# A change to a kernel

A Trainium2 kernel in raw Bass. Each change is traced through the code before it is run; then its result is given, and at the end why.

## The inputs

From the reference program:

~~~python
kernel_name = 'mk_adaln_d2_jaxref_r8_0219d5'
~~~

The reference program's inputs, by name, type and shape:

~~~text
L0_attn_x: float32 [8, 512, 128]
L0_attn_norm1_g: float32 [128]
L0_attn_norm1_b: float32 [128]
L0_attn_qkv_w: float32 [384, 128]
L0_attn_proj_w: float32 [128, 128]
L0_attn_proj_b: float32 [128]
L0_attn_norm2_g: float32 [128]
L0_attn_norm2_b: float32 [128]
L0_attn_fc1_w: float32 [512, 128]
L0_attn_fc1_b: float32 [512]
L0_attn_fc2_w: float32 [128, 512]
L0_attn_fc2_b: float32 [128]
L0_ffn_Wg: float32 [8, 128, 512]
L0_ffn_Wu: float32 [8, 128, 512]
L0_ffn_Wd: float32 [8, 512, 128]
L0_c: float32 [8, 128]
L0_wmod: float32 [128, 768]
L1_attn_Wqkv: float32 [128, 384]
L1_attn_Wout: float32 [128, 128]
L1_attn_head_scales: float32 [8]
L1_attn_head_dirs: float32 [8, 3]
L1_ffn_Wq: float32 [16, 64, 128]
L1_ffn_Wk: float32 [16, 64, 128]
L1_ffn_Wv: float32 [8, 64, 128]
L1_ffn_Ws: float32 [16, 8, 128]
L1_ffn_Wd: float32 [16, 8, 128]
L1_ffn_Wo: float32 [8, 128, 64]
L1_c: float32 [8, 128]
L1_wmod: float32 [128, 768]
~~~

## The kernel

This version passes the check below. Parts that the changes do not touch are left out, as marked.

~~~python
from contextlib import ExitStack
import concourse.bass as bass
from concourse import mybir
F32 = mybir.dt.float32
F32R = mybir.dt.float32r
BF16 = mybir.dt.bfloat16
ALU = mybir.AluOpType
ACT = mybir.ActivationFunctionType
X_AXIS = mybir.AxisListType.X
P = 128
NB = 8
T = 512
NT = T // P
H0, D0 = 16, 8
NJ = 4
NE = 8
H1, D1 = 8, 16
HS, DS = 16, 64
NP = HS // 2
NQ = 8
GROUP = 4
NG = HS // GROUP
TG = 8
OGN = P // TG
HALF = OGN // 2
NBACK = HS // 2 // NJ
QUERIES_AT = (8, 11)
BACK_AT = (13, 5)
MIXED_AT = (9, 10)
RESULT_AT = 12
BUILD_BEFORE = 4
HEAD1_SHARE, FINISH_SHARE = 0.35, 1.6
NPROD = 3
EPS_LN, EPS_ATTN = 1e-5, 1e-6
BIG = 3.0e38
MASKED = -1.0e30
SA0, CA0, GA0, SB0, CB0, GB0, SA1, CA1, GA1, SB1, CB1, GB1 = range(12)
LNS = 6
# ... lines 39 to 41 left out
MARKS = {"load": 1, "attn0": 24, "moe_in": 3, "experts": NE * NJ, "attn1": E1 + 6, "gates": 13,
         "values": NQ * NT + 1}
VALUES_V = [n for n in range(NQ * NT) if n % 4 == 3]
LAST_VALUES_V = [n for n in range(NQ * NT) if n % 2]
def values_v(b):
    return LAST_VALUES_V if isinstance(b[0], int) and sum(b) == NB - 1 else VALUES_V
def by_pool(n, by_v):
    return n - by_vector(n, by_v)
def by_vector(n, by_v):
    return sum(m < n for m in by_v)
def head_steps():
    steps = [("queries", 0), ("queries", 1)]
    for m in range(N2):
        i, h = m // HS, m % HS
        if i < NT - 1 and h in QUERIES_AT:
            steps.append(("queries", 2 * (i + 1) + QUERIES_AT.index(h)))
        if h == BACK_AT[0]:
            steps.append(("back", 2 * i))
        if i >= 1 and h == BACK_AT[1]:
            steps.append(("back", 2 * i - 1))
        if i >= 1 and h in MIXED_AT:
            steps.append(("mixed", 2 * (i - 1) + MIXED_AT.index(h)))
        if i >= 1 and h == RESULT_AT:
            steps.append(("result", i - 1))
        steps.append(("head", m))
    end = len(steps)
    steps += [("rest", 0)] * 5 + [("back", 2 * NT - 1)] + [("rest", 0)] * 4
    steps += [("mixed", 2 * (NT - 1)), ("mixed", 2 * NT - 1), ("rest", 0), ("result", NT - 1)]
    return steps, end
HEAD_STEPS, FINISH_AT = head_steps()
STEP_AT = {step: k for k, step in enumerate(HEAD_STEPS) if step[0] != "rest"}
TURN = [sum(kind != "rest" for kind, _ in HEAD_STEPS[:k + 1]) for k in range(len(HEAD_STEPS))]
NTURNS = TURN[-1]
COPIED = [sum(kind not in ("rest", "result", "back") for kind, _ in HEAD_STEPS[:k + 1]) for k in range(len(HEAD_STEPS))]
NCOPIED = COPIED[-1]
BUILD_AT = {STEP_AT["mixed", 2 * i] - BUILD_BEFORE: i for i in range(NT)}
MARKS["begin"] = BEGIN = 2
MARKS["heads"] = FINISH_AT - BEGIN
CLOSE_AT = STEP_AT["mixed", 2 * (NT - 1)]
MARKS["finish"] = (CLOSE_AT - FINISH_AT + 1) // 2
MARKS["close"] = len(HEAD_STEPS) + 1 - CLOSE_AT
CLOSE_BEHIND, BEGIN_BEHIND = 4, 28
def weight(name, m):
    return HEAD1_SHARE if name == "attn1" and A1 < m <= E1 else FINISH_SHARE if name == "finish" else 1
def mark_of(k):
    return k + 1 if k < BEGIN else k + 1 - BEGIN if k < FINISH_AT else (k - FINISH_AT) // 2 + 1 if k < CLOSE_AT else k + 1 - CLOSE_AT
def step_of(k):
    return (*HEAD_STEPS[k], TURN[k]) if 0 <= k < len(HEAD_STEPS) else ("rest", 0, 0)
def build(nc, a, row_table, out):
    ctx = ExitStack()
    with ctx:
        def sb(name, shape, dt=F32):
            return ctx.enter_context(nc.sbuf_tensor(name, shape, dt))
        def sem(name, per=0):
            s = ctx.enter_context(nc.semaphore(name))
            return s, per
# ... lines 98 to 127 left out
        HQ = HS // NQ
# ... lines 129 to 140 left out
        def part(at, shape):
            n = 1
            for x in shape:
                n *= x
            names = "abcd"[:len(shape)]
            v = arena[:, at:at + n]
            return v if len(shape) == 1 else v.rearrange(f"p ({' '.join(names)}) -> p {' '.join(names)}", **dict(zip(names, shape)))
# ... lines 148 to 192 left out
        mixv = sb("mixv", [P, NT, HS, NE])
        masko = sb("masko", [P, NT, HS, NE])
        maskR = sb("maskR", [P, NT * OGN, NE])
        pv = sb("pv", [P, 2, NE * DS])
        prod = sb("prod", [P, NPROD, HS * NE * DS // NQ])
        vals = sb("vals", [P, NT, HS, DS])
        keys = sb("keys", [P, HS, T], F32R)
        q_high = sb("q_high", [P, 3, HS // 2, P], F32R)
        q_low = sb("q_low", [P, 3, HS // 2, P], F32R)
        nmax = sb("nmax", [P, 2])
        pr = sb("pr", [P, 2, T])
        prT = sb("prT", [P, 3, T])
        oaT = sb("oaT", [P, NP, P])
        den = sb("den", [P, 2, HS])
        rden = sb("rden", [P, 2, HS // 2])
# ... lines 208 to 212 left out
        mask_rows = nc.dram_tensor("mask_rows", (NT * P, HS * NE), F32, kind="Internal").ap()
        out_rows = nc.dram_tensor("out_rows", (NT, P, HS * DS), F32, kind="Internal").ap()
        bank = [ctx.enter_context(nc.psum_tensor(f"bank{i}", [P, T], F32)) for i in range(8)]
        F0, F1, F2, F3, S0, S1, TB, OB = bank
        def tiles(t):
            return t[:, :].rearrange("p (i c) -> p i c", i=NT)
        def wait(eng, s, b, k):
            number, offset = b
            k += offset * s[1]
            assert isinstance(number, int) or s[1] + k > 0, (s[0], offset, k)
            if not (isinstance(number, int) and number * s[1] + k <= 0):
                eng.wait_ge(s[0], number * s[1] + k)
# ... lines 225 to 305 left out
        pv_ps = sem("pv_ps", NT)
        pv_r = sem("pv_r", NT)
        vprod_r = sem("vprod_r", by_pool(NQ * NT, VALUES_V))
        vprod_v = sem("vprod_v", len(VALUES_V))
        vals_r = sem("vals_r", NQ * NT)
        k_ps = sem("k_ps", NP)
        kh_r = sem("kh_r", HS)
        ks_r = sem("ks_r", NP)
        ql_r = sem("ql_r", 2 * NT)
        q_both = sem("q_both", 2 * NT)
        s_ps = sem("s_ps", NTURNS)
        s_out = sem("s_out", NCOPIED)
        nmax_r = sem("nmax_r", N2)
        p_T = sem("p_T", N2)
        pT_r = sem("pT_r", N2)
        hdB_r = sem("hdB_r", 1)
# ... lines 322 to 328 left out
        on_r = sem("on_r", 2 * NT)
# ... lines 330 to 332 left out
        xout_r = sem("xout_r", NT)
# ... lines 334 to 375 left out
        NTURN = len(turns)
        def schedule(stages, work):
            running = {}
            def marks_of(parts):
                return [(name, b, m) for name, b, *some in parts for m in (some[0] if some else range(1, MARKS[name] + 1))]
            def run(name, b, m):
                if name in stages:
                    if m == 1:
                        running[name] = [stages[name](b), 0]
                    stage = running[name]
                    while stage[1] < m:
                        stage[1] = next(stage[0], 10 ** 6)
            for main, beside in work:
                main, beside = marks_of(main), marks_of(beside)
                total = sum(weight(name, m) for name, _, m in beside)
                done = before = 0
                for n, mark in enumerate(main, 1):
                    run(*mark)
                    while done < len(beside) and (before * len(main) < n * total or n == len(main)):
                        before += weight(beside[done][0], beside[done][2])
                        run(*beside[done])
                        done += 1
        FRONT_A = ("load", "attn0", "moe_in")
        FRONT_B = ("attn1", "gates")
        def program(eng, stages):
            def of(names, b, offset=0):
                return [(name, (b, offset)) for name in names]
            def after_heads(b, offset=0):
                return [("finish", (b, offset)), ("values", (b, offset + 1), range(1, CLOSE_BEHIND + 1)), ("close", (b, offset)),
                        ("values", (b, offset + 1), range(CLOSE_BEHIND + 1, BEGIN_BEHIND + 1)), ("begin", (b, offset + 1)),
                        ("values", (b, offset + 1), range(BEGIN_BEHIND + 1, MARKS["values"] + 1))]
# ... lines 407 to 411 left out
                eng.reg_mov(second, b)
                c = eng.snap(second, min_val=1, max_val=NB - 2)
                schedule(stages, [(of(("experts",), c, 1), after_heads(c, -1))])
            last = NB - 1
            schedule(stages, [(of(("heads",), last - 1), of(FRONT_B, last)),
                              (after_heads(last, -1), []), (of(("heads", "finish", "close"), last), [])])
        def queries_of(bank_k, odd):
            return bank_k[DS * odd:DS * odd + DS, :].rearrange("p (a t) -> p a t", a=4)
        def own_half(part, j, odd):
            return part[DS * odd:DS * odd + DS, j % 3, :, :].rearrange("p (a o) t -> p a o t", o=2)[:, :, odd, :]
        def other_half(part, j, odd):
            return part[DS - DS * odd:2 * DS - DS * odd, j % 3, :, :].rearrange("p (a o) t -> p a o t", o=2)[:, :, odd, :]
        def value_piece(n):
            i, q = n // NQ, n % NQ
            return (prod[:, n % NPROD, :].rearrange("p (h d e) -> p h d e", h=HQ, e=NE),
                    pv[:, i % 2, :].rearrange("p (e d) -> p d e", e=NE).unsqueeze(1).to_broadcast([P, HQ, DS, NE]),
                    mixv[:, i, HQ * q:HQ * q + HQ, :].unsqueeze(2).to_broadcast([P, HQ, DS, NE]))
        @block.sync
        def _(sp):
# ... lines 431 to 446 left out
            def expert(b, e):
                wait(sp, down_ps, b, NJ * (e - 1) if e >= 2 else 0)
                sp.dma_start(Wg[:, e % 2, :], a["L0_ffn_Wg"][e, :, :]).then_inc(experts_in[e % 2][0], 16)
                sp.dma_start(Wu[:, e % 2, :], a["L0_ffn_Wu"][e, :, :]).then_inc(experts_in[e % 2][0], 16)
                sp.dma_start(Wd[:, e % 2, :, :], a["L0_ffn_Wd"][e, :, :].rearrange("(j p) c -> p j c", p=P)).then_inc(experts_in[e % 2][0], 16)
            def experts(b):
                for e in range(2, NE):
                    yield NJ * (e - 1) + 2
                    expert(b, e)
                yield MARKS["experts"]
            def load(b):
                wait(sp, x3_r, b, 0)
                sp.dma_start(xin[:, :, :], a["L0_attn_x"][bass.ds(b[0] + b[1], 1), :, :].rearrange("o (i p) c -> p (o i) c", p=P)).then_inc(x_in[0], 16)
                if isinstance(b[0], int) and sum(b) == 0:
                    sp.wait_ge(table_out[0], 16)
                sp.dma_start(rows0[:, :, :].rearrange("p m c -> p (m c)"), row_table[bass.ds(b[0] + b[1], 1), 0:3 * P].to_broadcast([P, 3 * P])).then_inc(x_in[0], 16)
                wait(sp, WoutG_r, b, 0)
                sp.dma_start(rows1a[:, :], row_table[bass.ds(b[0] + b[1], 1), 3 * P:4 * P].to_broadcast([P, P])).then_inc(rows1a_in[0], 16)
                expert(b, 0)
                expert(b, 1)
                yield 1
            def values(b):
                wait(sp, masko_r, b, 1)
                sp.dma_start(mask_rows.rearrange("(i p) c -> p i c", p=P), masko[:, :, :, :].rearrange("p i h e -> p i (h e)")).then_inc(mask_out[0], 16)
                yield CLOSE_BEHIND
                wait(sp, mask_out, b, 16)
                sp.dma_start(maskR[:, :, :], mask_rows.rearrange("(n t) (h e) -> (t h) n e", t=TG, e=NE)).then_inc(mask_in[0], 16)
                yield NQ * NT // 2
                wait(sp, xout_r, b, 0)
                sp.dma_start(rows1b[:, :], row_table[bass.ds(b[0] + b[1], 1), 4 * P:5 * P].to_broadcast([P, P])).then_inc(rows1b_in[0], 16)
                yield MARKS["values"]
            def head_rows(b, i):
                wait(sp, on_r, b, 2 * (i + 1))
                sp.dma_start(out_rows[i, :, :], on[:, :, :].rearrange("p h d -> p (h d)")).then_inc(on_out[0], 16)
                wait(sp, on_out, b, 16 * (i + 1))
                sp.dma_start(onR[:, :, :], out_rows[i, :, :].rearrange("(g t) (h d) -> (t h) g d", t=TG, d=DS)).then_inc(onR_in[0], 16)
            def heads(b):
                for i in range(NT - 1):
                    yield mark_of(STEP_AT["back", 2 * i + 1] + 1)
                    head_rows(b, i)
                yield MARKS["heads"]
            def finish(b):
                yield MARKS["finish"] - 1
                head_rows(b, NT - 1)
                yield MARKS["finish"]
            def close(b):
                yield MARKS["close"] - 1
                wait(sp, xout_r, b, NT)
                sp.dma_start(out[bass.ds(b[0] + b[1], 1), :, :].rearrange("o (i p) c -> p (o i) c", p=P), xout[:, :, :]).then_inc(stored[0], 16)
                yield MARKS["close"]
# ... lines 497 to 518 left out
            def cut(tile, n, size, inner, k):
                view = tile.rearrange("p (n s) -> p n s", n=n)
                g.affine_select(out=view, in_=view, compare_op=ALU.is_ge, fill=0.0, base=0,
                                pattern=[[-size, n], [0, inner]], channel_multiplier=1).then_inc(const_g[0], 1)
                g.wait_ge(const_g[0], k)
                g.affine_select(out=view, in_=view, compare_op=ALU.is_ge, fill=0.0, base=size - 1,
                                pattern=[[size, n], [0, inner]], channel_multiplier=-1).then_inc(const_g[0], 1)
# ... lines 526 to 532 left out
            def rstd_of(b, n):
                wait(g, ln_eps, b, n + 1)
                g.tensor_tensor(rstd[:, :], vareps[:, :], minus_half[:, :], ALU.pow).then_inc(ln_rstd[0], 1)
            def attn0(b):
                rstd_of(b, 0)
                yield 1
                rstd_of(b, 1)
                yield 14
                rstd_of(b, 2)
                wait(g, x2_r, b, 1)
                g.tensor_tensor(x2g, x2[:, :, :], rows0[:, 2:3, :].to_broadcast([P, NT, P]), ALU.mult).then_inc(x2g_r[0], 1)
                wait(g, x2g_r, b, 1)
                wait(g, x_in, b, 32)
                g.tensor_tensor(xg[:, :, :], x2g, xin[:, :, :], ALU.add).then_inc(xg_r[0], 1)
                yield 24
            def moe_in(b):
                rstd_of(b, 3)
                yield 3
# ... lines 551 to 582 left out
            def values(b):
                wait(g, mix_g, b, 3)
                for n in range(NQ * NT):
                    if n not in values_v(b):
                        wait(g, pv_r, b, n // NQ + 1)
                        if n >= NPROD:
                            wait(g, vals_r, b, n - NPROD + 1)
                        g.tensor_tensor(*value_piece(n), ALU.mult).then_inc(vprod_r[0], 1)
                    yield n + 1
            def heads(b):
                wait(g, rows1b_in, b, 16)
                g.tensor_tensor(WoG[:, :, :], WoT[:, :, :], rows1b[0:DS, :].unsqueeze(1).to_broadcast([DS, NE, P]), ALU.mult).then_inc(WoG_r[0], 1)
                yield MARKS["heads"]
# ... lines 596 to 598 left out
        def _(pe):
            def transposes(dst, src, src_tiles=NT):
                for i in range(src_tiles):
                    last = pe.transpose(dst[:, i * P:(i + 1) * P], src(i), ident[:, :])
                return last
# ... lines 604 to 629 left out
            def ln_turn(b, n, dst):
                wait(pe, ln_n, b, n + 1)
                transposes(dst, lambda i: nrm[:, i, :]).then_inc(ln_T[0], 1)
# ... lines 633 to 685 left out
            def moe_in(b):
                yield 2
                ln_turn(b, 3, F1)
                yield 3
# ... lines 690 to 713 left out
            def attn1(b):
# ... lines 715 to 731 left out
                for n in range(N1 + 3):
                    if n < N1:
# ... lines 734 to 740 left out
                        pe.matmul(f[:, 0:w], q1T[:, i * P:(i + 1) * P], k1z[:, h, 0:w], start=True, stop=False, skip_group_check=True)
                        pe.matmul(f[:, w - P:w], ident_bf[:, :], causal_bf[:, :], start=False, stop=True, skip_group_check=True).then_inc(s1_ps[0], 1)
                    if 2 <= n <= N1 + 1:
                        m = n - 2
# ... lines 745 to 772 left out
            def gates(b):
                wait(pe, ln_evac, b, 5)
                wait(pe, x5_r, b, 1)
                for k, f in enumerate((F0, F2)):
                    for i in range(2):
                        t = 2 * k + i
                        last = pe.matmul(f[:, i * 256:(i + 1) * 256], hdT[:, t * P:(t + 1) * P], gatesT[:, :], start=True, stop=True)
                    last.then_inc(gate_ps[0], 1)
                yield MARKS["gates"]
            def values(b):
                wait(pe, pT_r, b, 0)
                wait(pe, oa_r, b, 0)
                for n in range(NQ * NT):
                    if n == 0:
                        for i in range(2):
                            pe.matmul((TB, OB)[i][:, :], hdT[:, i * P:(i + 1) * P], WvT[:, :], start=True, stop=True).then_inc(pv_ps[0], 1)
                    if n % NQ == 0 and n // NQ in (1, 2):
                        i = n // NQ + 1
                        if i == 2:
                            wait(pe, s_out, b, 0)
                            wait(pe, xout_r, b, 0)
                        pe.matmul((S0, S1)[i % 2][:, :], hdT[:, i * P:(i + 1) * P], WvT[:, :], start=True, stop=True).then_inc(pv_ps[0], 1)
                    if n % 4 == 2:
                        p = n // 4
                        if p < 2:
                            wait(pe, hdB_r, b, 1)
                            wait(pe, pv_r, b, p + 1)
                        if p >= 2:
                            wait(pe, ks_r, b, p - 1)
                        pe.matmul((TB, OB)[p % 2][:, :], WkT[:, p * P:(p + 1) * P], hdB[:, :], start=True, stop=True).then_inc(k_ps[0], 1)
                    yield n + 1
            def begin(b):
                wait(pe, pv_r, b, NT)
                yield from steps(b, 0, BEGIN)
            def heads(b):
                wait(pe, ks_r, b, NP)
                yield from steps(b, BEGIN, FINISH_AT)
            def finish(b):
                yield from steps(b, FINISH_AT, CLOSE_AT)
            def close(b):
                yield from steps(b, CLOSE_AT, len(HEAD_STEPS) + 1)
            def steps(b, first, end):
                for k in range(first, end):
                    kind, x, turn = step_of(k)
                    bank_k = (S0, S1)[turn % 2]
                    if kind != "rest" and turn > 2:
                        before = TURN.index(turn - 2)
                        what, y = HEAD_STEPS[before]
                        if what == "result":
                            wait(pe, xout_r, b, y + 1)
                        elif what == "back":
                            wait(pe, on_r, b, y + 1)
                        else:
                            wait(pe, s_out, b, COPIED[before])
                        if what == "queries":
                            wait(pe, ql_r, b, y + 1)
                    if kind == "queries":
                        for p in range(4):
                            last = pe.matmul(bank_k[:, p * P:(p + 1) * P], WqT[:, (4 * (x % 2) + p) * P:(4 * (x % 2) + p + 1) * P], hdB[:, (x // 2) * P:(x // 2 + 1) * P], start=True, stop=True)
                        last.then_inc(s_ps[0], 1)
                    if kind == "head":
                        i, h = x // HS, x % HS
                        j = 2 * i + h // (HS // 2)
                        h2 = h % (HS // 2)
                        if h2 == 0:
                            wait(pe, q_both, b, j + 1)
                        pe.matmul(bank_k[:, :], q_high[:, j % 3, h2, :], keys[:, h, :], start=True, stop=False)
                        pe.matmul(bank_k[:, :], q_low[:, j % 3, h2, :], keys[:, h, :], start=False, stop=True).then_inc(s_ps[0], 1)
                    if kind == "back":
                        wait(pe, oa_r, b, NBACK * (x + 1))
                        for p in range(NJ):
                            last = pe.transpose(bank_k[:, p * P:(p + 1) * P], oaT[:, NJ * (x % 2) + p, :], ident[:, :])
                        last.then_inc(s_ps[0], 1)
                    if kind == "mixed":
                        wait(pe, onR_in, b, 16 * (x // 2 + 1))
                        wait(pe, spread_r, b, x // 2 + 1)
                        for g in range(HALF):
                            n = HALF * (x % 2) + g
                            last = pe.matmul(bank_k[0:DS, g * NE * TG:(g + 1) * NE * TG], onR[:, n, :], spread[:, n, :], start=True, stop=True)
                        last.then_inc(s_ps[0], 1)
                    if kind == "result":
                        wait(pe, s_out, b, COPIED[STEP_AT["mixed", 2 * x + 1]])
                        wait(pe, WoG_r, b, 1)
                        for e in range(NE):
                            last = pe.matmul(bank_k[:, 0:P], ymT[:, e, :], WoG[:, e, :], start=(e == 0), stop=(e == NE - 1))
                        last.then_inc(s_ps[0], 1)
                    kind, m, turn = step_of(k - 2)
                    if kind == "head":
                        wait(pe, s_out, b, COPIED[k - 2])
                        if m >= 1:
                            wait(pe, pT_r, b, m)
                        transposes(TB, lambda j: pr[:, m % 2, j * P:(j + 1) * P]).then_inc(p_T[0], 1)
                    kind, m, turn = step_of(k - 3)
                    if kind == "head" and m % 2:
# ... lines 867 to 884 left out
        def _(s):
# ... lines 886 to 901 left out
            def ln_out(b, n, dst, src, scale, bias):
                wait(s, ln_T, b, n)
                s.activation(dst, src, ACT.Identity, scale=scale, bias=bias).then_inc(ln_evac[0], 1)
# ... lines 905 to 925 left out
            def moe_in(b):
                yield 2
                wait(s, modB_r, b, 1)
                ln_out(b, 3, h1T[:, :], F1[:, :], modB[:, CB0:CB0 + 1], modB[:, SB0:SB0 + 1])
                yield 3
            def experts(b):
                for n in range(NE * NJ):
                    wait(s, gu_g, b, n + 1)
                    if n >= 2:
                        wait(s, act_r, b, n - 1)
                    s.activation(silu[:, n % 2, :], F0[:, :], ACT.Silu).then_inc(silu_r[0], 1)
                    yield n + 1
                yield MARKS["experts"]
            def attn1(b):
# ... lines 940 to 942 left out
                wait(s, qkv1_ps, b, 1)
                s.activation(q1T[:, :], F0[:, :], ACT.Copy).then_inc(q1_r[0], 1)
                wait(s, qkv1_ps, b, 3)
                s.activation(v1[:, :, :, 0:D1], F3[:, :].rearrange("p (i h d) -> p i h d", i=NT, h=H1), ACT.Copy).then_inc(v1_r[0], 1)
                wait(s, k1_r, b, 1)
                for h in range(H1 // 2):
                    s.activation(k1z[:, h, :], k1T, ACT.Copy, scale=head_of16[:, h:h + 1]).then_inc(k1z_r[0][0], 1)
                yield A1
                for n in range(N1 + 2):
                    if n >= 2:
                        m = n - 2
                        w = (m // H1 + 1) * P
                        wait(s, p1_T, b, m + 1)
                        s.activation(p1T[:, m % 2, 0:w], F3[:, 0:w], ACT.Copy).then_inc(p1T_r[0], 1)
                    if n < N1:
                        w = (n // H1 + 1) * P
# ... lines 959 to 964 left out
                wait(s, att1_T, b, 1)
                s.activation(attT[:, :], F0[:, :], ACT.Copy).then_inc(attT1_r[0], 1)
                yield E1 + 5
                wait(s, pv_ps, b, 0)
                ln_out(b, 5, hdT[:, :], F1[:, :], modB[:, CB1:CB1 + 1], modB[:, SB1:SB1 + 1])
                yield MARKS["attn1"]
            def gates(b):
                for k, f in enumerate((F0, F2)):
                    wait(s, gate_ps, b, k + 1)
                    for i in range(2):
                        last = s.activation(gate[:, :, 2 * k + i, :, :].rearrange("p g h e -> p g (h e)"),
                                            f[:, i * 256:(i + 1) * 256].rearrange("p (g c) -> p g c", g=2), ACT.Copy)
                    last.then_inc(gate_r[0], 1)
                yield 7
                wait(s, topk_v, b, 6)
                s.activation(sigd[:, :, :], top[:, :, 0:NT * HS], ACT.Exp, scale=-1.0).then_inc(sig_e[0], 1)
                yield MARKS["gates"]
            def values(b):
                wait(s, vals_r, b, 0)
                for n in range(NQ * NT):
                    if n == 0 or n % NQ == NQ // 2:
                        for i in (0, 1) if n == 0 else (n // NQ + 1,) if 1 <= n // NQ < NT - 1 else ():
                            wait(s, pv_ps, b, i + 1)
                            if i >= 2:
                                wait(s, vals_r, b, NQ * (i - 1))
                            s.activation(pv[:, i % 2, :], (TB, OB, S0, S1)[i][:, :], ACT.Copy).then_inc(pv_r[0], 1)
                    if n % 4 == 3:
                        p = n // 4
                        wait(s, k_ps, b, p + 1)
                        for odd in range(2):
                            r = DS * odd
                            s.activation(keys[r:r + DS, 2 * p + odd, :], (TB, OB)[p % 2][r:r + DS, :], ACT.Copy).then_inc(kh_r[0], 1)
                    if n == 0:
                        wait(s, ql_r, b, 0)
                        s.activation(hdB[:, :], hdT[:, :], ACT.Copy).then_inc(hdB_r[0], 1)
                    if n == NQ * NT // 2:
                        wait(s, stored, b, 0)
                        wait(s, rden_r, b, 0)
                        s.activation(xout[:, :, :], x5[:, :, :], ACT.Copy).then_inc(xcopy_r[0], 1)
                    yield n + 1
            def begin(b):
                yield from steps(b, 0, BEGIN)
            def heads(b):
                yield from steps(b, BEGIN, FINISH_AT)
            def finish(b):
                yield from steps(b, FINISH_AT, CLOSE_AT)
            def close(b):
                yield from steps(b, CLOSE_AT, len(HEAD_STEPS) + 1)
            def steps(b, first, end):
                for k in range(first, end):
                    kind, m, _ = step_of(k - 4)
                    if kind == "head" and m % GROUP == GROUP - 1:
                        c, i = m // GROUP, m // HS
                        wait(s, o_ps, b, c + 1)
                        s.activation(oaT[:, GROUP // 2 * (c % NG):GROUP // 2 * (c % NG + 1), :].rearrange("p h q -> p (h q)"), OB[:, 0:GROUP // 2 * P], ACT.Copy).then_inc(oa_r[0], 1)
                    kind, m, _ = step_of(k - 2)
                    if kind == "head":
                        wait(s, p_T, b, m + 1)
                        s.activation(prT[:, m % 3, :], TB[:, :], ACT.Copy).then_inc(pT_r[0], 1)
                    kind, x, _ = step_of(k - 2)
                    if kind == "queries":
                        wait(s, ql_r, b, x + 1)
                        for part in (q_high, q_low):
                            for odd in range(2):
                                last = s.activation(other_half(part, x, odd), own_half(part, x, odd), ACT.Copy)
                        last.then_inc(q_both[0], 1)
                    kind, x, turn = step_of(k)
                    bank_k = (S0, S1)[turn % 2]
                    if kind == "queries":
                        wait(s, s_ps, b, turn)
                        for odd in range(2):
                            last = s.activation(own_half(q_high, x, odd), queries_of(bank_k, odd), ACT.Copy)
                        last.then_inc(s_out[0], 1)
                    if kind == "head":
                        wait(s, nmax_r, b, x + 1)
                        if x >= 2:
                            wait(s, p_T, b, x - 1)
                        i, h = x // HS, x % HS
                        if h == 0 and i >= 2:
                            wait(s, rden_r, b, 2 * (i - 1))
                        s.activation(pr[:, x % 2, :], bank_k[:, :], ACT.Exp, bias=nmax[:, x % 2:x % 2 + 1], accum_out=den[:, i % 2, h:h + 1]).then_inc(s_out[0], 1)
                    if kind == "mixed":
                        wait(s, s_ps, b, turn)
                        if x % 2 == 0 and x:
                            wait(s, xout_r, b, x // 2)
                        to = ymT[:, :, P // 2 * (x % 2):P // 2 * (x % 2 + 1)].rearrange("d e (g t) -> d g e t", t=TG)
                        of = bank_k[0:DS, :].rearrange("d (g e t) -> d g e t", g=HALF, e=NE)
                        s.activation(to, of, ACT.Copy).then_inc(s_out[0], 1)
                    if k + 1 == end or mark_of(k + 1) > mark_of(k):
                        yield mark_of(k)
# ... lines 1055 to 1058 left out
        def _(v):
# ... lines 1060 to 1098 left out
            def floor_gate(g, s, w, k):
                v.tensor_scalar(s, g, 0.0, 2.0, ALU.is_ge, ALU.mult).then_inc(setup_v[0], 1)
                v.wait_ge(setup_v[0], k + 1)
                v.tensor_scalar(s, s, -1.0, None, ALU.add).then_inc(setup_v[0], 1)
                v.wait_ge(setup_v[0], k + 2)
                v.tensor_tensor(w, g, s, ALU.mult).then_inc(setup_v[0], 1)
                v.wait_ge(setup_v[0], k + 3)
                v.tensor_scalar(w, w, 0.25, None, ALU.max).then_inc(setup_v[0], 1)
                v.wait_ge(setup_v[0], k + 4)
                v.tensor_tensor(g, w, s, ALU.mult).then_inc(setup_v[0], 1)
                v.wait_ge(setup_v[0], k + 5)
# ... lines 1110 to 1123 left out
            def stats_of(b, n, src):
                for i in range(NT):
                    last = v.bn_stats(stats[:, i, :], src[:, i, :])
                last.then_inc(ln_stats[0], 1)
                wait(v, ln_stats, b, n + 1)
                v.memset(pause[:, :], 0.0)
                for i in range(NT):
                    last = v.bn_aggr(mv[:, i, :], stats[:, i, :])
                last.then_inc(ln_mv[0], 1)
                wait(v, ln_mv, b, n + 1)
                v.tensor_scalar(vareps[:, :], mv[:, :, 1], EPS_LN, None, ALU.add).then_inc(ln_eps[0], 1)
            def norm_of(b, n, src):
                wait(v, ln_rstd, b, n + 1)
                for i in range(NT):
                    last = v.tensor_scalar(nrm[:, i, :], src[:, i, :], mv[:, i, 0:1], rstd[:, i:i + 1], ALU.subtract, ALU.mult)
                last.then_inc(ln_n[0], 1)
# ... lines 1140 to 1203 left out
            def moe_in(b):
                wait(v, ln_evac, b, 0)
                v.tensor_scalar(modB[:, :], mod[:, bass.ds(b[0] + b[1], 1), :].rearrange("p o m -> p (o m)"), 1.0, None, ALU.mult).then_inc(modB_r[0], 1)
                wait(v, x3_r, b, 1)
                stats_of(b, 3, x3)
                yield 1
                norm_of(b, 3, x3)
                yield 3
            def experts(b):
                for n in range(NE * NJ):
                    wait(v, silu_r, b, n + 1)
                    wait(v, gu_u, b, n + 1)
                    if n >= 3:
                        wait(v, down_ps, b, n - 2)
                    v.tensor_tensor(act[:, n % 3, :], (F2, F3)[n % 2][:, :], silu[:, n % 2, :], ALU.mult).then_inc(act_r[0], 1)
                    yield n + 1
            def attn1(b):
# ... lines 1221 to 1234 left out
                for n in range(N1 + 3):
# ... lines 1236 to 1239 left out
                    if n < N1:
                        w = (n // H1 + 1) * P
                        wait(v, s1_ps, b, n + 1)
                        if n >= 2:
                            wait(v, p1_r, b, n - 1)
                        v.tensor_reduce(nmax1[:, n % 2:n % 2 + 1], (F0, F2)[n % 2][:, 0:w], X_AXIS, ALU.max, negate=True).then_inc(nmax1_r[0], 1)
                    yield A1 + 1 + n
                wait(v, o1_ps, b, NT)
# ... lines 1248 to 1262 left out
            def gates(b):
# ... lines 1264 to 1266 left out
                def wide(t):
                    return t.unsqueeze(2).to_broadcast([P, n, NE])
                wait(v, gate_r, b, 2)
                v.tensor_reduce(top[:, 0, :], g, X_AXIS, ALU.max).then_inc(topk_v[0], 1)
                for r in range(2):
                    one = (oh1, oh2)[r]
# ... lines 1273 to 1278 left out
                    wait(v, topk_g, b, r + 1)
                    v.tensor_reduce(pick[:, :], cand, X_AXIS, ALU.max).then_inc(topk_v[0], 1)
                    yield 4 + 6 * r
                    wait(v, topk_v, b, k + 3)
                    v.tensor_tensor(one, cand, wide(pick[:, :]), ALU.is_equal).then_inc(topk_v[0], 1)
                    yield 5 + 6 * r
                    if r == 0:
# ... lines 1286 to 1288 left out
                        wait(v, topk_v, b, 5)
                        v.tensor_reduce(top[:, 1, :], g, X_AXIS, ALU.max).then_inc(topk_v[0], 1)
                        yield 7
                wait(v, sig_e, b, 1)
# ... lines 1293 to 1297 left out
                wait(v, mask_in, b, 0)
                v.tensor_tensor(masko[:, :, :, :].rearrange("p i h e -> p (i h) e"), oh1[:, half:n, :], oh2[:, half:n, :], ALU.add).then_inc(masko_r[0], 1)
                yield MARKS["gates"]
            def values(b):
                wait(v, mix_g, b, 3)
                wait(v, oa_r, b, 0)
                for n in range(NQ * NT + 1):
# ... lines 1305 to 1309 left out
                    if n >= 1:
                        m = n - 1
                        i, q = m // NQ, m % NQ
                        if m not in values_v(b):
                            wait(v, vprod_r, b, by_pool(m + 1, values_v(b)))
                        else:
                            wait(v, vprod_v, b, by_vector(m + 1, values_v(b)))
                        v.tensor_reduce(vals[:, i, HQ * q:HQ * q + HQ, :], prod[:, m % NPROD, :].rearrange("p (h d e) -> p h d e", h=HQ, e=NE), X_AXIS, ALU.add).then_inc(vals_r[0], 1)
                    if n % 4 == 3:
                        p = n // 4
                        for odd in range(2):
                            r = DS * odd
                            wait(v, kh_r, b, 2 * p + odd + 1)
                            last = v.tensor_tensor(keys[DS - r:2 * DS - r, 2 * p + odd, :], (TB, OB)[p % 2][r:r + DS, :], keys[r:r + DS, 2 * p + odd, :], ALU.subtract)
                        last.then_inc(ks_r[0], 1)
                    yield n + 1
            def begin(b):
                yield from steps(b, 0, BEGIN)
            def heads(b):
                wait(v, xcopy_r, b, 1)
                yield from steps(b, BEGIN, FINISH_AT)
            def finish(b):
                yield from steps(b, FINISH_AT, CLOSE_AT)
            def close(b):
                yield from steps(b, CLOSE_AT, len(HEAD_STEPS) + 1)
            def steps(b, first, end):
                for k in range(first, end):
                    kind, m, _ = step_of(k - 1)
                    if kind == "result":
                        wait(v, s_ps, b, TURN[k - 1])
                        v.tensor_tensor(xout[:, m, :], (S0, S1)[TURN[k - 1] % 2][:, 0:P], xout[:, m, :], ALU.add).then_inc(xout_r[0], 1)
                    kind, m, turn = step_of(k)
                    if kind == "head":
                        wait(v, s_ps, b, turn)
                        if m >= 2:
                            wait(v, s_out, b, COPIED[STEP_AT["head", m - 2]])
                        v.tensor_reduce(nmax[:, m % 2:m % 2 + 1], (S0, S1)[turn % 2][:, :], X_AXIS, ALU.max, negate=True).then_inc(nmax_r[0], 1)
                    kind, m, turn = step_of(k - 1)
                    if kind == "queries":
                        wait(v, s_out, b, COPIED[k - 1])
                        for odd in range(2):
                            last = v.tensor_tensor(own_half(q_low, m, odd), queries_of((S0, S1)[turn % 2], odd), own_half(q_high, m, odd), ALU.subtract)
                        last.then_inc(ql_r[0], 1)
                    kind, m, turn = step_of(k - 1)
                    if kind == "back":
                        half = slice(HS // 2 * (m % 2), HS // 2 * (m % 2) + HS // 2)
                        wait(v, s_out, b, COPIED[STEP_AT["head", HS // 2 * (m + 1) - 1]])
                        v.reciprocal(rden[:, m % 2, :], den[:, m // 2 % 2, half]).then_inc(rden_r[0], 1)
                        wait(v, rden_r, b, m + 1)
                        wait(v, s_ps, b, turn)
                        v.tensor_tensor(on[:, half, :], (S0, S1)[turn % 2][:, :].rearrange("p (h d) -> p h d", d=DS), rden[:, m % 2, :].unsqueeze(2).to_broadcast([P, HS // 2, DS]), ALU.mult).then_inc(on_r[0], 1)
                    if k in BUILD_AT:
                        i = BUILD_AT[k]
                        wait(v, mask_in, b, 16)
                        if i:
                            wait(v, s_ps, b, TURN[STEP_AT["mixed", 2 * i - 1]])
                        v.tensor_tensor(spread[:, :, :].rearrange("p g (e t) -> p (g e) t", t=TG),
                                        maskR[:, OGN * i:OGN * i + OGN, :].rearrange("p g e -> p (g e)").unsqueeze(2).to_broadcast([P, OGN * NE, TG]),
                                        head_of16[:, :].unsqueeze(1).to_broadcast([P, OGN * NE, TG]), ALU.mult).then_inc(spread_r[0], 1)
                    if k + 1 == end or mark_of(k + 1) > mark_of(k):
                        yield mark_of(k)
# ... lines 1371 to 1373 left out
NAMES = ['L0_attn_x', 'L0_attn_norm1_g', 'L0_attn_norm1_b', 'L0_attn_qkv_w', 'L0_attn_proj_w', 'L0_attn_proj_b',
# ... lines 1375 to 1378 left out
def kernel(**inputs):
# ... lines 1380 to 1385 left out
    for name in NAMES:
        x = _np.ascontiguousarray(inputs[name])
        arrays[f"in_{name}"] = x
        aps[name] = nc.dram_tensor(f"in_{name}", x.shape, _mybir.dt.from_np(x.dtype), kind="ExternalInput").ap()
    out = nc.dram_tensor("out_0", (NB, T, P), F32, kind="ExternalOutput").ap()
    row_table = nc.dram_tensor("row_table", (NB, 5 * P), F32, kind="Internal").ap()
# ... lines 1392 to 1395 left out
~~~

## The check

Each version is built for the chip and then run in the instruction-level simulator with its race detector on. The run must end, and the outputs must be finite and agree with the reference within bounds. A version can fail by a data race, a semaphore race, a deadlock, NaN or inf, wrong values, a read of memory that it has not written, or a refusal by the build. The simulator fills memory that was never written with NaN and refuses most reads of bytes that still belong to an earlier tile.

## Change 1, to the kernel above

~~~diff
--- before.py
+++ after.py
@@ -24,9 +24,9 @@
 OGN = P // TG
 HALF = OGN // 2
 NBACK = HS // 2 // NJ
-QUERIES_AT = (8, 11)
-BACK_AT = (13, 5)
-MIXED_AT = (9, 10)
+QUERIES_AT = (4, 8)
+BACK_AT = (14, 6)
+MIXED_AT = 10
 RESULT_AT = 12
 BUILD_BEFORE = 4
 HEAD1_SHARE, FINISH_SHARE = 0.35, 1.6
@@ -59,8 +59,8 @@
             steps.append(("back", 2 * i))
         if i >= 1 and h == BACK_AT[1]:
             steps.append(("back", 2 * i - 1))
-        if i >= 1 and h in MIXED_AT:
-            steps.append(("mixed", 2 * (i - 1) + MIXED_AT.index(h)))
+        if i >= 1 and h == MIXED_AT:
+            steps += [("mixed", 2 * (i - 1)), ("mixed", 2 * i - 1)]
         if i >= 1 and h == RESULT_AT:
             steps.append(("result", i - 1))
         steps.append(("head", m))
@@ -196,9 +196,8 @@
         pv = sb("pv", [P, 2, NE * DS])
         prod = sb("prod", [P, NPROD, HS * NE * DS // NQ])
         vals = sb("vals", [P, NT, HS, DS])
-        keys = sb("keys", [P, HS, T], F32R)
-        q_high = sb("q_high", [P, 3, HS // 2, P], F32R)
-        q_low = sb("q_low", [P, 3, HS // 2, P], F32R)
+        keys = sb("keys", [P, NP, T])
+        qs = sb("qs", [P, 3, NP // 2, P])
         nmax = sb("nmax", [P, 2])
         pr = sb("pr", [P, 2, T])
         prT = sb("prT", [P, 3, T])
@@ -309,10 +308,7 @@
         vprod_v = sem("vprod_v", len(VALUES_V))
         vals_r = sem("vals_r", NQ * NT)
         k_ps = sem("k_ps", NP)
-        kh_r = sem("kh_r", HS)
-        ks_r = sem("ks_r", NP)
-        ql_r = sem("ql_r", 2 * NT)
-        q_both = sem("q_both", 2 * NT)
+        keys_r = sem("keys_r", NP)
         s_ps = sem("s_ps", NTURNS)
         s_out = sem("s_out", NCOPIED)
         nmax_r = sem("nmax_r", N2)
@@ -415,12 +411,6 @@
             last = NB - 1
             schedule(stages, [(of(("heads",), last - 1), of(FRONT_B, last)),
                               (after_heads(last, -1), []), (of(("heads", "finish", "close"), last), [])])
-        def queries_of(bank_k, odd):
-            return bank_k[DS * odd:DS * odd + DS, :].rearrange("p (a t) -> p a t", a=4)
-        def own_half(part, j, odd):
-            return part[DS * odd:DS * odd + DS, j % 3, :, :].rearrange("p (a o) t -> p a o t", o=2)[:, :, odd, :]
-        def other_half(part, j, odd):
-            return part[DS - DS * odd:2 * DS - DS * odd, j % 3, :, :].rearrange("p (a o) t -> p a o t", o=2)[:, :, odd, :]
         def value_piece(n):
             i, q = n // NQ, n % NQ
             return (prod[:, n % NPROD, :].rearrange("p (h d e) -> p h d e", h=HQ, e=NE),
@@ -798,46 +788,50 @@
                             wait(pe, hdB_r, b, 1)
                             wait(pe, pv_r, b, p + 1)
                         if p >= 2:
-                            wait(pe, ks_r, b, p - 1)
+                            wait(pe, keys_r, b, p - 1)
                         pe.matmul((TB, OB)[p % 2][:, :], WkT[:, p * P:(p + 1) * P], hdB[:, :], start=True, stop=True).then_inc(k_ps[0], 1)
                     yield n + 1
             def begin(b):
                 wait(pe, pv_r, b, NT)
                 yield from steps(b, 0, BEGIN)
             def heads(b):
-                wait(pe, ks_r, b, NP)
+                wait(pe, keys_r, b, NP)
                 yield from steps(b, BEGIN, FINISH_AT)
             def finish(b):
                 yield from steps(b, FINISH_AT, CLOSE_AT)
             def close(b):
                 yield from steps(b, CLOSE_AT, len(HEAD_STEPS) + 1)
+            def free(b, turn):
+                if turn > 2:
+                    before = TURN.index(turn - 2)
+                    what, y = HEAD_STEPS[before]
+                    if what == "result":
+                        wait(pe, xout_r, b, y + 1)
+                    elif what == "back":
+                        wait(pe, on_r, b, y + 1)
+                    else:
+                        wait(pe, s_out, b, COPIED[before])
             def steps(b, first, end):
                 for k in range(first, end):
                     kind, x, turn = step_of(k)
                     bank_k = (S0, S1)[turn % 2]
-                    if kind != "rest" and turn > 2:
-                        before = TURN.index(turn - 2)
-                        what, y = HEAD_STEPS[before]
-                        if what == "result":
-                            wait(pe, xout_r, b, y + 1)
-                        elif what == "back":
-                            wait(pe, on_r, b, y + 1)
-                        else:
-                            wait(pe, s_out, b, COPIED[before])
-                        if what == "queries":
-                            wait(pe, ql_r, b, y + 1)
+                    if kind == "head":
+                        for odd in range(0 if x % 2 else 2):
+                            free(b, turn + odd)
+                    elif kind != "rest":
+                        free(b, turn)
                     if kind == "queries":
                         for p in range(4):
                             last = pe.matmul(bank_k[:, p * P:(p + 1) * P], WqT[:, (4 * (x % 2) + p) * P:(4 * (x % 2) + p + 1) * P], hdB[:, (x // 2) * P:(x // 2 + 1) * P], start=True, stop=True)
                         last.then_inc(s_ps[0], 1)
-                    if kind == "head":
-                        i, h = x // HS, x % HS
-                        j = 2 * i + h // (HS // 2)
-                        h2 = h % (HS // 2)
-                        if h2 == 0:
-                            wait(pe, q_both, b, j + 1)
-                        pe.matmul(bank_k[:, :], q_high[:, j % 3, h2, :], keys[:, h, :], start=True, stop=False)
-                        pe.matmul(bank_k[:, :], q_low[:, j % 3, h2, :], keys[:, h, :], start=False, stop=True).then_inc(s_ps[0], 1)
+                    if kind == "head" and x % 2 == 0:
+                        i, p = x // HS, x % HS // 2
+                        j, r = 2 * i + p // (NP // 2), p % (NP // 2)
+                        if r == 0:
+                            wait(pe, s_out, b, COPIED[STEP_AT["queries", j]])
+                        for odd in range(2):
+                            half = slice(DS * odd, DS * odd + DS)
+                            pe.matmul((S0, S1)[(turn + odd) % 2][:, :], qs[half, j % 3, r, :], keys[half, p, :], start=True, stop=True).then_inc(s_ps[0], 1)
                     if kind == "back":
                         wait(pe, oa_r, b, NBACK * (x + 1))
                         for p in range(NJ):
@@ -991,11 +985,8 @@
                     if n % 4 == 3:
                         p = n // 4
                         wait(s, k_ps, b, p + 1)
-                        for odd in range(2):
-                            r = DS * odd
-                            s.activation(keys[r:r + DS, 2 * p + odd, :], (TB, OB)[p % 2][r:r + DS, :], ACT.Copy).then_inc(kh_r[0], 1)
+                        s.activation(keys[:, p, :], (TB, OB)[p % 2][:, :], ACT.Copy).then_inc(keys_r[0], 1)
                     if n == 0:
-                        wait(s, ql_r, b, 0)
                         s.activation(hdB[:, :], hdT[:, :], ACT.Copy).then_inc(hdB_r[0], 1)
                     if n == NQ * NT // 2:
                         wait(s, stored, b, 0)
@@ -1021,20 +1012,11 @@
                     if kind == "head":
                         wait(s, p_T, b, m + 1)
                         s.activation(prT[:, m % 3, :], TB[:, :], ACT.Copy).then_inc(pT_r[0], 1)
-                    kind, x, _ = step_of(k - 2)
-                    if kind == "queries":
-                        wait(s, ql_r, b, x + 1)
-                        for part in (q_high, q_low):
-                            for odd in range(2):
-                                last = s.activation(other_half(part, x, odd), own_half(part, x, odd), ACT.Copy)
-                        last.then_inc(q_both[0], 1)
                     kind, x, turn = step_of(k)
                     bank_k = (S0, S1)[turn % 2]
                     if kind == "queries":
                         wait(s, s_ps, b, turn)
-                        for odd in range(2):
-                            last = s.activation(own_half(q_high, x, odd), queries_of(bank_k, odd), ACT.Copy)
-                        last.then_inc(s_out[0], 1)
+                        s.activation(qs[:, x % 3, :, :].rearrange("p a t -> p (a t)"), bank_k[:, :], ACT.Copy).then_inc(s_out[0], 1)
                     if kind == "head":
                         wait(s, nmax_r, b, x + 1)
                         if x >= 2:
@@ -1315,13 +1297,6 @@
                         else:
                             wait(v, vprod_v, b, by_vector(m + 1, values_v(b)))
                         v.tensor_reduce(vals[:, i, HQ * q:HQ * q + HQ, :], prod[:, m % NPROD, :].rearrange("p (h d e) -> p h d e", h=HQ, e=NE), X_AXIS, ALU.add).then_inc(vals_r[0], 1)
-                    if n % 4 == 3:
-                        p = n // 4
-                        for odd in range(2):
-                            r = DS * odd
-                            wait(v, kh_r, b, 2 * p + odd + 1)
-                            last = v.tensor_tensor(keys[DS - r:2 * DS - r, 2 * p + odd, :], (TB, OB)[p % 2][r:r + DS, :], keys[r:r + DS, 2 * p + odd, :], ALU.subtract)
-                        last.then_inc(ks_r[0], 1)
                     yield n + 1
             def begin(b):
                 yield from steps(b, 0, BEGIN)
@@ -1338,18 +1313,6 @@
                     if kind == "result":
                         wait(v, s_ps, b, TURN[k - 1])
                         v.tensor_tensor(xout[:, m, :], (S0, S1)[TURN[k - 1] % 2][:, 0:P], xout[:, m, :], ALU.add).then_inc(xout_r[0], 1)
-                    kind, m, turn = step_of(k)
-                    if kind == "head":
-                        wait(v, s_ps, b, turn)
-                        if m >= 2:
-                            wait(v, s_out, b, COPIED[STEP_AT["head", m - 2]])
-                        v.tensor_reduce(nmax[:, m % 2:m % 2 + 1], (S0, S1)[turn % 2][:, :], X_AXIS, ALU.max, negate=True).then_inc(nmax_r[0], 1)
-                    kind, m, turn = step_of(k - 1)
-                    if kind == "queries":
-                        wait(v, s_out, b, COPIED[k - 1])
-                        for odd in range(2):
-                            last = v.tensor_tensor(own_half(q_low, m, odd), queries_of((S0, S1)[turn % 2], odd), own_half(q_high, m, odd), ALU.subtract)
-                        last.then_inc(ql_r[0], 1)
                     kind, m, turn = step_of(k - 1)
                     if kind == "back":
                         half = slice(HS // 2 * (m % 2), HS // 2 * (m % 2) + HS // 2)
@@ -1358,6 +1321,12 @@
                         wait(v, rden_r, b, m + 1)
                         wait(v, s_ps, b, turn)
                         v.tensor_tensor(on[:, half, :], (S0, S1)[turn % 2][:, :].rearrange("p (h d) -> p h d", d=DS), rden[:, m % 2, :].unsqueeze(2).to_broadcast([P, HS // 2, DS]), ALU.mult).then_inc(on_r[0], 1)
+                    kind, m, turn = step_of(k)
+                    if kind == "head":
+                        wait(v, s_ps, b, turn)
+                        if m >= 2:
+                            wait(v, s_out, b, COPIED[STEP_AT["head", m - 2]])
+                        v.tensor_reduce(nmax[:, m % 2:m % 2 + 1], (S0, S1)[turn % 2][:, :], X_AXIS, ALU.max, negate=True).then_inc(nmax_r[0], 1)
                     if k in BUILD_AT:
                         i = BUILD_AT[k]
                         wait(v, mask_in, b, 16)
~~~

### Trace

1. Hunks in order.
   - `QUERIES_AT`, `BACK_AT` and `MIXED_AT` move to (4, 8), (14, 6) and 10, and both mixed steps are appended together.
   - `keys` becomes [P, 8, 512] F32, and `qs` [P, 3, 4, 128] F32 replaces `q_high` and `q_low`.
   - `keys_r` replaces `kh_r`, `ks_r`, `ql_r` and `q_both`, and the three half helpers go.
   - PE: `keys_r` waits, a `free` function, and score matmuls issued two at a time on even heads into S0 and S1 from partition halves.
   - ScalarE: one key copy, no `ql_r` wait before `hdB`, one query copy, no swap copies.
   - VectorE: no residual subtractions, and the head maximum moves after the back block.

2. Step list. Steps 0 and 1 are queries 0 and 1, and head 0 is step 2 with turn 3. Insertions fall only before heads 4, 6, 8, 10, 12 and 14 of a tile, all even. Heads x and x+1 with x even are therefore adjacent, and `turn + 1` is the turn of head x+1. In a middle tile the order is: queries, 4, 5, back, 6, 7, queries, 8, 9, mixed, mixed, 10, 11, result, 12, 13, back, 14, 15. `.index` is gone from the tuple use, and the printed code has no other use of `MIXED_AT`.

3. Does `s_ps` still count turns? Head 0 raises it to 3 and then 4; head 1 raises nothing. Queries 2 before head 4 is turn 7, and the counts before it are 2 + 4 = 6. Heads 62 and 63 likewise raise their own turns. Every increment is on a PE matmul or transpose, and the skill's TensorE page says matmuls complete in program order, so each count names one turn.

4. Bank reuse. `free(b, turn)` and `free(b, turn + 1)` wait for the uses two turns earlier. For head 0 these are queries 0 and 1: `s_out` 1 and 2. For head 2 they are heads 0 and 1. For head 10 they are the two mixed steps, and for head 12 head 11 and the result. Odd heads skip `free`, but their bank was cleared by the even step. `TURN.index` finds the real step, since rests repeating a turn come later.

5. Can the early wait for turn+1 close a cycle? At PE step k (head x even, k-1 = head x-1), PE needs the Exp of head x-1. ScalarE at step k-1 needs the transposes of the head two steps back, issued by PE at k-1, plus `nmax_r` and `p_T` for x-3, done by then. VectorE's maximum for x-1 needs `s_ps`, already raised with x-2. No dependence reaches PE step k.

6. Back before head 6 or 14: PE at head step k waits `on_r`. VectorE writes `on` at its own step k, formerly after the maximum of step k, which waits on PE's matmul. That would be a cycle, but the maximum now stands below the back block. The back block needs `s_out` of head 8(m+1)-1 (head 7 for m=0, head 15 for m=1) and the transposes at k-1. A result before head 12 is also handled at the top of step k, so `xout_r` arrives first. Queries and mixed before a head are copied by ScalarE at k-1. All of these resolve.

7. Group output. Back 0 at head 14 needs `oa_r` 2, made four steps after head 7. Back 1 at head 22 needs 4, made four steps after head 15. Back 7 is at FINISH_AT+5, with its copy at FINISH_AT+3. `oaT` reuse: slots 4 to 7 are rewritten after groups ending at head 27 or later, whose `o_ps` follows back 1 in PE order. The o matmul itself is left out.

8. `on`, whose back block shows no `on_out` wait. Back 2 at head 30 writes half 0 while the DMA of tile 0 may read it. VectorE's result step at head 28 waited on a PE matmul issued after mixed, which waited `onR_in`, which followed `on_out`. That orders it; the same chain protects `onR` against its next DMA.

9. SP places `head_rows` two steps past the odd back in `heads`, and for back 7 at the last mark of `finish`. With back at K, `on_r` comes at K+1, the DMA at K+2 (for back 7 at the last mark of `finish`), and mixed at K+6 (K+5 in the last tile). `spread` is built four steps before mixed, after waiting for the previous tile's second mixed. Nothing waits forward. The part of `program` that pairs stages is left out.

10. `qs` indices. `x % HS // 2` gives p in 0..7, j = 2i + p//4 and r = p%4. Query step x multiplies `WqT` block 4*(x%2)+p, so pair 4 lands in j=1, r=0, with the odd head in partitions 64..127. `keys` pair p comes from `WkT` block p with the same halves. Scores at head 8 use j=1 and `s_out` 2; head 16 uses j=2, copied at head 4.

11. Overwrites of `qs`. Queries 3, before head 8, fills slot 0, last read by heads 0 to 7. ScalarE waits for `s_ps` of that query turn, and PE finished those matmuls earlier. Queries 2 fills an unused slot in tile 0; query 4 before head 20 takes slot 1, last read by head 15. Across batches ScalarE has waited `p_T` of head 63, which covers slots 0 and 1, and `keys` too.

12. Removed `ql_r` waits. `hdB` is read only by key matmuls and query matmuls in print; ScalarE already waited `k_ps` and each query's `s_ps`. VectorE no longer reads query or key banks, so `s_out` and `keys_r` suffice. TB/OB: key p waits `keys_r` p-1, meaning key p-2 copied; heads wait for all 8 before transposing into TB. S0/S1 in values: `s_out` and `xout_r` at batch end cover the mixed and result reads; back 7 was covered when mixed 7 waited `on_r` 8. `begin` waits `pv_r` NT before queries 0 and 1.

13. Operand legality. Both score operands are F32 with K=64, starting at partition 0 or 64, N=512, one bank of 2048 bytes. The two row tiles of a pair write different banks, and `free` waits before a bank is used again, so the skill's PSUM rule against row tiles sharing a bank is kept. Each matmul is its own start/stop group. The query copy is 4 × 128 = 512 on both sides. Dropping the split into F32R parts for full F32 does not lose accuracy. Storage shrinks.

14. `den` and `nmax`. Exp of head 32 waits `rden_r` 2, from back 1 at head 22. `nmax` still waits for the Exp two heads before. `ymT`: mixed 2 at head 42 waits `xout_r` 1, made at head 28.

15. Weighing. No fault is found. The riskiest access is the early matmul of head x+1 into the bank just used by a back step; `free(b, turn + 1)` closes it, with the moved maximum keeping it free of a cycle. The residual doubt is in the omitted parts. The forecast is a pass.

Verdict before the run: it passes the check (chance of passing: 88 in 100).

### Result

The version passed the check. It also gave the right result on a Trainium2 chip.

## Why change 1 passed

A near version deadlocked:

~~~text
DeadlockException: Deadlock detected!
simulate(): machine quiescent with 7 timeline(s) still parked — deadlock:
  Core 0: ACT waits for PE, PE waits for ACT.
  The program has branches, so an instruction said to be still to come may never run.
  Core 0: ACT is stuck at I-8059 (Activation, kernel.py:991): s_ps (Sem190) is 89 and must be >= 92. PE I-1832 (Matmult, kernel.py:834) adds 1 on each pass of its loop, and PE is stuck in that loop at I-12320; 273 more instructions would add to it.
[cut]
~~~

From that version to this one:

~~~diff
--- before.py
+++ after.py
@@ -988,5 +988,4 @@
                         s.activation(keys[:, p, :], (TB, OB)[p % 2][:, :], ACT.Copy).then_inc(keys_r[0], 1)
                     if n == 0:
-                        wait(s, s_ps, b, 0)
                         s.activation(hdB[:, :], hdT[:, :], ACT.Copy).then_inc(hdB_r[0], 1)
                     if n == NQ * NT // 2:
~~~

The easiest place to break is the overwrite of `hdB` at n == 0 of `values`. The change removes `wait(s, ql_r, b, 0)` there, and `after_heads` runs the next batch's first `CLOSE_BEHIND` = 4 value marks before the current `close`.

No replacement wait is needed. ScalarE's own stream has already met `wait(s, s_ps, b, turn)` for each query turn, the last of them before head 40, and `wait(s, k_ps, b, p + 1)` for each key matmul. These cover every printed read of `hdB`.

The near version put `wait(s, s_ps, b, 0)` there. With the next batch's b, `wait` asks for all NTURNS of the batch before: 64 heads + 8 queries + 8 backs + 8 mixed + 4 results = 92. The last three turns, mixed 6, mixed 7 and result 3, lie in `close`, which ScalarE reaches only after this copy. The message fits exactly: `s_ps` is 89 and must be >= 92, with ACT and PE waiting for each other. The line PE stops at is not named, but the printed code points to one: PE also runs the first four value marks before `close`, and at n == 2 its `wait(pe, hdB_r, b, 1)` needs the very `hdB` copy that ScalarE holds back.

The rule comes from the code: a wait must not ask for increments that depend on later work of the waiting engine. The moved head maximum obeys it too, since `on_r` is now raised before VectorE waits for the next head's scores; the old order was not run with the score matmuls issued two at a time.

The trace in hindsight. The forecast was right. Step 12 decided it: "ScalarE already waited `k_ps` and each query's `s_ps`" is why the removed wait left no race. It did not set down that the copy runs ahead of `close`, the fact on which the near version failed. Step 6 found the other real risk, the order of back block and maximum. Recounted: back 7 is turn 89, so `free` for mixed 7, turn 91, does wait `on_r` 8, as step 12 says. Steps 7 and 9 left the o matmul and part of `program` open; the simulator pass settles both for the simulator, and the separate chip run gave the right result.

To carry over. When a wait is removed or replaced in a stage that is issued ahead of the previous batch's last stage, check that earlier waits on the same engine cover the buffer's readers, and that any new wait's count needs no turn from the stage still to be issued.
